# A change to a kernel

A Trainium2 kernel in raw Bass. Each change is traced through the code before it is run; then its result is given, and at the end why.

## The inputs

From the reference program:

~~~python
kernel_name = 'mk_adaln_ffn_d2_seqx_r8_d9a4bb'
~~~

The reference program's inputs, by name, type and shape:

~~~text
x: float32 [16, 128, 128]
itok_B_0_8: int32 [16]
itok_B_0_15: int32 [16]
L0_cond_W1: float32 [10, 128, 32]
L0_cond_b1: float32 [10, 32]
L0_cond_W2: float32 [10, 32, 128]
L0_cond_b2: float32 [10, 128]
L0_cond_gamma: float32 [10, 128]
L0_cond_beta: float32 [10, 128]
L0_ffn_wqkv: float32 [2, 128, 1536]
L0_ffn_q_scale: float32 [2, 64]
L0_ffn_k_scale: float32 [2, 64]
L0_ffn_wo: float32 [2, 512, 128]
L0_ffn_ln_g: float32 [2, 128]
L0_ffn_ln_b: float32 [2, 128]
L0_ffn_w1: float32 [2, 128, 682]
L0_ffn_b1: float32 [2, 682]
L0_ffn_w2: float32 [2, 341, 128]
L0_ffn_b2: float32 [2, 128]
L1_cond_weights: float32 [16, 128, 128]
L1_cond_b: float32 [16, 128]
L1_ffn_W_fc: float32 [512, 128]
L1_ffn_ln_w: float32 [512]
L1_ffn_ln_b: float32 [512]
L1_ffn_W_proj: float32 [128, 512]
~~~

## The kernel

This version passes the check below. Parts that the changes do not touch are left out, as marked.

~~~python
from contextlib import ExitStack
import numpy as np
import concourse.bass as bass
from concourse import mybir
F32 = mybir.dt.float32
BF16 = mybir.dt.bfloat16
I32 = mybir.dt.int32
F32R = mybir.dt.float32r
ACT = mybir.ActivationFunctionType
ALU = mybir.AluOpType
AX = mybir.AxisListType
P = 128
SEQS, TOK, DIM = 16, 128, 128
HALF = DIM // 2
HEADS, HD = 8, 64
INNER = HEADS * HD
DEPTH = 2
HID = int(DIM * 4 * 2 / 3)
NCH = 3
CH = -(-HID // NCH)
CHUNKS = [(c * CH, min(CH, HID - c * CH)) for c in range(NCH)]
ADIM = 32
FC = 512
W2_AT, GAMMA_AT, BETA_AT, B1_AT, COND = ADIM, ADIM + DIM, ADIM + DIM + 1, ADIM + DIM + 2, ADIM + DIM + 3
GSEQ = 4
GROUPS = SEQS // GSEQ
GTOK = GSEQ * TOK
SKEW = 130
WINDOW = 64
QK_SCALE = 8.0
LN_EPS = 1e-5
RSQRT_MAGIC = float(0x5F3759DF)
NEWTON = 3
RSQRT_OPS = 1 + 3 * NEWTON
class Chain:
    def __init__(self, eng, sem, base):
        self.eng, self.sem, self.base, self.n = eng, sem, base, 0
    def add(self, instruction):
        instruction.then_inc(self.sem, 1)
        self.n += 1
    def wait(self, upto=None):
        self.eng.wait_ge(self.sem, self.base + (self.n if upto is None else upto))
def rsqrt(vec, chain, x, y, t, between=iter(())):
    def wait():
        upto = chain.n
        next(between, None)
        chain.wait(upto)
    chain.add(vec.tensor_scalar(y.bitcast(I32), x.bitcast(I32), -0.5, RSQRT_MAGIC, ALU.mult, ALU.add))
    for _ in range(NEWTON):
# ... lines 50 to 52 left out
        chain.add(vec.scalar_tensor_tensor(out=t, in0=t, scalar=-0.5, in1=x, op0=ALU.mult, op1=ALU.mult))
        wait()
        chain.add(vec.scalar_tensor_tensor(out=y, in0=t, scalar=1.5, in1=y, op0=ALU.add, op1=ALU.mult))
    chain.wait()
def product(pe, out, left, right):
    (lh, ll), (rh, rl) = left, right
    pe.matmul(out, lh, rh, start=True, stop=False)
    pe.matmul(out, lh, rl, start=False, stop=False)
    return pe.matmul(out, ll, rh, start=False, stop=True)
def at_least(eng, sem, value):
    if not isinstance(value, int) or value > 0:
        eng.wait_ge(sem, value)
class StageSemaphores:
    def __init__(self, nc, ctx):
        self.nc, self.ctx, self.made = nc, ctx, {}
    def __call__(self, name):
        if name not in self.made:
            self.made[name] = self.ctx.enter_context(self.nc.semaphore(name))
        return self.made[name]
    def clear(self, eng):
        for made in self.made.values():
            eng.sem_clear(made)
class Memory:
    def __init__(self, nc, ctx):
        def sb(name, shape, dt=F32):
            return ctx.enter_context(nc.sbuf_tensor(name, shape, dt))
        self.bank = ctx.enter_context(nc.psum_tensor("bank", [P, 8, 512], F32))
# ... lines 80 to 91 left out
        self.mv = sb("mv", [P, SEQS, 2])
        self.ve = sb("ve", [P, SEQS])
        self.rstd = sb("rstd", [P, SEQS])
# ... lines 95 to 97 left out
        self.cwc = sb("cwc", [P, SEQS, DIM + 1])
        self.wqkv = sb("wqkv", [P, DEPTH, 3 * INNER])
        self.wqkv2 = [sb(f"wqkv_{k}", [P, DEPTH, 3 * INNER], F32R) for k in ("hi", "lo")]
        self.wo = sb("wo", [P, DEPTH, INNER // P, DIM])
        self.w1 = sb("w1", [P, DEPTH, 2 * HID])
        self.w1s = [sb(f"w1_{k}", [P, DEPTH, 2 * HID], F32R) for k in ("hi", "lo")]
# ... lines 104 to 111 left out
        self.wfT = sb("wfT", [P, FC], F32R)
# ... lines 113 to 116 left out
def prepare_and_adapt(nc, m, a, upcoming):
    with ExitStack() as ctx:
        sem = lambda name: ctx.enter_context(nc.semaphore(name))
        sb = lambda name, shape: ctx.enter_context(nc.sbuf_tensor(name, shape, F32))
# ... lines 121 to 134 left out
        mv = sb("c_mv", [P, SEQS, 2])
        ve = sb("c_ve", [P, SEQS])
        rstd = sb("c_rstd", [P, SEQS])
        tmp = sb("c_tmp", [P, SEQS])
        PX, PH, PA, PN = 0, 2, 4, 6
        block = ctx.enter_context(nc.Block())
        def load_cond(eng, g, j):
            s = GSEQ * g + j
            lang = eng.value_load(m.idx[0:1, 0, s:s + 1], min_val=0, max_val=9)
            eng.dma_start(m.cond[:, s:s + 1, :], a["cond"][bass.ds(lang, 1), :, :].rearrange("o p n -> p o n"))\
                .then_inc(cond_loaded[g][j // 2], 16)
        def to_residual(scale_bias, g):
            for j in range(GSEQ):
                s = GSEQ * g + j
                for k in range(2):
                    rows = slice(k * HALF, (k + 1) * HALF)
                    last = scale_bias(m.res[rows, s, k:k + TOK], m.bank[rows, PN + g % 2, j * P:(j + 1) * P],
                                      m.cond[rows, s, GAMMA_AT:GAMMA_AT + 1], m.cond[rows, s, BETA_AT:BETA_AT + 1])
            return last
        @block.sync
        def _(sp):
            sp.dma_start(m.idx[:, :, :], a["idx"].rearrange("k (o s) -> o k s", o=1)).then_inc(idx_loaded, 16)
            sp.dma_start(m.ident[:, :], a["ident"]).then_inc(const_loaded, 16)
            sp.wait_ge(idx_loaded, 16)
            for g in range(GROUPS):
                for j in range(2):
                    load_cond(sp, g, j)
            sp.dma_start(m.wqkv[:, :, :], a["wqkv"].rearrange("l p n -> p l n")).then_inc(qkv_loaded, 16)
            for dst, name in ((m.mask[:, :], "mask"), (m.rope[:, :, :, :], "rope")):
                sp.dma_start(dst, a[name]).then_inc(table_loaded, 16)
            sp.dma_start(m.qks[:, :, :, :].rearrange("p l t d -> p (l t d)"),
                         a["qks"].partition_broadcast(P)).then_inc(table_loaded, 16)
            sp.dma_start(m.w1[:, :, :], a["w1"].rearrange("l p n -> p l n")).then_inc(w1_loaded, 16)
            for k, name in enumerate(("ln_g0", "ln_b0", "b2")):
                sp.dma_start(m.cols[:, k, :], a[name].rearrange("l p -> p l"),
                             allow_slow_non_contiguous=True).then_inc(w1_loaded, 16)
            for c, (at, n) in enumerate(CHUNKS):
                for half in range(2):
                    sp.dma_start(m.b1[0:n, :, half * NCH + c],
                                 a["b1"][:, half * HID + at:half * HID + at + n].rearrange("l p -> p l"),
                                 allow_slow_non_contiguous=True).then_inc(w1_loaded, 16)
            sp.dma_start(m.wo[:, :, :, :], a["wo"].rearrange("l (c p) n -> p l c n", p=P)).then_inc(rest_loaded, 16)
            for c, (at, n) in enumerate(CHUNKS):
                sp.dma_start(m.w2[0:n, :, c, :], a["w2"][:, at:at + n, :].rearrange("l p n -> p l n"))\
                    .then_inc(rest_loaded, 16)
            for k, name in enumerate(("ln_w", "ln_b")):
                sp.dma_start(m.ln1[:, k, :], a[name].rearrange("(c p) -> p c", p=P),
                             allow_slow_non_contiguous=True).then_inc(rest_loaded, 16)
            sp.wait_ge(rest_loaded, 16 * (3 + NCH))
        @block.gpsimd
        def _(pool):
            pool.memset(m.ones[:, :], 1.0).then_inc(filled, 1)
            pool.wait_ge(idx_loaded, 16)
            for g in range(GROUPS):
                for j in range(2, GSEQ):
                    load_cond(pool, g, j)
                if g == 0:
                    pool.wait_ge(filled, 1)
                    pool.memset(m.res[:, :, :], 0.0).then_inc(filled, 1)
            for layer in range(DEPTH):
                pool.wait_ge(split, layer + 1)
                at_least(pool, split_lo, layer)
                pool.tensor_tensor(m.wqkv2[1][:, layer, :], m.wqkv[:, layer, :],
                                   m.wqkv2[0][:, layer, :].bitcast(F32), ALU.subtract).then_inc(split_lo, 1)
            for layer in range(DEPTH):
                pool.wait_ge(w1_hi, layer + 1)
                pool.wait_ge(split_lo, DEPTH + layer)
                pool.tensor_tensor(m.w1s[1][:, layer, :], m.w1[:, layer, :], m.w1s[0][:, layer, :].bitcast(F32),
                                   ALU.subtract).then_inc(split_lo, 1)
            pool.wait_ge(split_lo, 2 * DEPTH)
            Attention.first_step(upcoming.gpsimd(pool))
        @block.tensor
        def _(pe):
            def turn_x(g):
                pe.wait_ge(x_loaded[g], 16)
                at_least(pe, xt_sb, g - 1)
                for j in range(GSEQ):
                    mm = pe.transpose(m.bank[:, PX + g % 2, j * P:(j + 1) * P], m.x_in[:, GSEQ * g + j, :],
                                      m.ident[:, :])
                mm.then_inc(xt_mm, 1)
            def down_project(g):
                pe.wait_ge(xt_sb, g + 1)
                for loaded in cond_loaded[g]:
                    pe.wait_ge(loaded, 16 * GSEQ // 2)
                at_least(pe, h1_sb, g - 1)
                for j in range(GSEQ):
                    mm = pe.matmul(m.bank[0:ADIM, PH + g % 2, j * P:(j + 1) * P], m.cond[:, GSEQ * g + j, 0:ADIM],
                                   m.xT[:, GSEQ * g + j, :], start=True, stop=True)
                mm.then_inc(h1_mm, 1)
            def up_project(g):
                pe.wait_ge(h1_sb, g + 1)
                at_least(pe, sum_sb, g - 1)
                for j in range(GSEQ):
                    mm = pe.matmul(m.bank[:, PA + g % 2, j * P:(j + 1) * P], h1[:, g % 2, j, :],
                                   m.cond[0:ADIM + 1, GSEQ * g + j, W2_AT:W2_AT + DIM], start=True, stop=True)
                mm.then_inc(ad_mm, 1)
            def turn_back(g):
                pe.wait_ge(xn_sb, g + 1)
                at_least(pe, res_sb, g - 1)
                for j in range(GSEQ):
                    mm = pe.transpose(m.bank[:, PN + g % 2, j * P:(j + 1) * P], xr[:, GSEQ * g + j, :],
                                      m.ident[:, :])
                mm.then_inc(xn_mm, 1)
# ... lines 238 to 241 left out
            pe.wait_ge(sums, 2)
            pe.matmul(m.bank[:, PN, 0:2], m.ones[:, :], m.absum[:, :], start=True, stop=True).then_inc(sum_all, 1)
            down_project(0)
            turn_x(2)
# ... lines 246 to 276 left out
        def _(act):
            for g in range(GROUPS):
                act.dma_start(m.x_in[:, GSEQ * g:GSEQ * (g + 1), :],
                              a["x"][GSEQ * g:GSEQ * (g + 1), :, :].rearrange("s t d -> t s d"))\
                    .then_inc(x_loaded[g], 16)
            act.dma_start(m.wf[:, 0, :].rearrange("p (c n) -> p c n", c=4),
                          a["W_fc"].rearrange("(c p) n -> p c n", p=P)).then_inc(tern_loaded, 16)
            act.dma_start(m.wf[:, 1, :], a["W_proj"]).then_inc(tern_loaded, 16)
            def copy_x(g):
                act.wait_ge(xt_mm, g + 1)
                act.copy(m.xT[:, GSEQ * g:GSEQ * (g + 1), :].rearrange("p s t -> p (s t)"),
                         m.bank[:, PX + g % 2, :]).then_inc(xt_sb, 1)
            def relu(g):
                act.wait_ge(h1_mm, g + 1)
                at_least(act, ad_mm, g - 1)
                for j in range(GSEQ):
                    last = act.activation(h1[0:ADIM, g % 2, j, :], m.bank[0:ADIM, PH + g % 2, j * P:(j + 1) * P],
                                          ACT.Relu, bias=m.cond[0:ADIM, GSEQ * g + j, B1_AT:B1_AT + 1])
                last.then_inc(h1_sb, 1)
            def residual_of(g):
                act.wait_ge(xn_mm, g + 1)
                to_residual(lambda dst, src, gamma, beta: act.activation(dst, src, ACT.Identity, scale=gamma,
                                                                         bias=beta), g).then_inc(res_sb, 1)
            copy_x(0)
            copy_x(1)
            relu(0)
            copy_x(2)
            relu(1)
            copy_x(3)
            relu(2)
            relu(3)
            act.wait_ge(qkv_loaded, 16)
            for layer in range(DEPTH):
                act.copy(m.wqkv2[0][:, layer, :], m.wqkv[:, layer, :]).then_inc(split, 1)
            act.wait_ge(turned, 1)
            act.copy(m.wfT[:, :], m.bank[:, PX, :])
            act.copy(m.wpT[:, :, :].rearrange("p c n -> p (c n)"), m.bank[:, PX + 1, :])
            act.wait_ge(filled, 2)
            residual_of(0)
            act.wait_ge(res_sb, 1)
            upcoming.split_hi(act)
            act.wait_ge(res_sb, 2)
            residual_of(2)
            for layer in range(DEPTH):
                act.wait_ge(scaled, layer + 1)
                act.copy(m.w1s[0][:, layer, :], m.w1[:, layer, :]).then_inc(w1_hi, 1)
            Attention.first_step(upcoming.scalar(act))
        @block.vector
        def _(dve):
# ... lines 326 to 342 left out
            for k in range(2):
                last = vec.scalar_tensor_tensor(out=m.wf[:, k, :], in0=m.wf[:, k, :], scalar=m.thr[:, k:k + 1],
                                                in1=m.wneg[:, k, :], op0=ALU.is_gt, op1=ALU.subtract)
            last.then_inc(ternary, 1)
            norm_chain = Chain(dve, stat_steps, 0)
            def add_adapter(g):
                dve.wait_ge(ad_mm, g + 1)
                s = slice(GSEQ * g, GSEQ * (g + 1))
                vec.tensor_tensor(xr[:, s, :].rearrange("p s t -> p (s t)"), m.bank[:, PA + g % 2, :],
                                  m.x_in[:, s, :].rearrange("p s t -> p (s t)"), ALU.add).then_inc(sum_sb, 1)
                dve.wait_ge(sum_sb, g + 1)
                row_stats(vec, norm_chain, xr[:, s, :], stats[:, s, :])
            def normalise(g):
                s = slice(GSEQ * g, GSEQ * (g + 2))
                inverse_deviation(vec, norm_chain, stats[:, s, :], mv[:, s, :], ve[:, s], rstd[:, s], tmp[:, s],
                                  DIM)
                for h in (g, g + 1):
                    for t in range(GSEQ * h, GSEQ * (h + 1)):
                        last = vec.tensor_scalar(xr[:, t, :], xr[:, t, :], mv[:, t, 0:1], rstd[:, t:t + 1],
                                                 ALU.subtract, ALU.mult)
                    last.then_inc(xn_sb, 1)
            def residual_of(g):
                dve.wait_ge(xn_mm, g + 1)
                dve.wait_ge(res_sb, g)
                to_residual(lambda dst, src, gamma, beta: vec.tensor_scalar(dst, src, gamma, beta,
                                                                            ALU.mult, ALU.add), g)\
                    .then_inc(res_sb, 1)
# ... lines 370 to 379 left out
            for layer in range(DEPTH):
                for k in range(2):
                    vec.tensor_tensor(m.tab[:, layer, k, :, :], m.rope[:, k, :, :], m.qks[:, layer, :, :],
                                      ALU.mult).then_inc(tables, 1)
            upcoming.split_lo(dve)
            residual_of(1)
            dve.wait_ge(b1_mm, 1)
            for layer in range(DEPTH):
                vec.tensor_scalar(m.w1[:, layer, :], m.w1[:, layer, :], m.cols[:, 0, layer:layer + 1],
                                  None, ALU.mult).then_inc(scaled, 1)
                for k in range(2 * NCH):
                    n = CHUNKS[k % NCH][1]
# ... lines 392 to 397 left out
def row_stats(vec, chain, rows, stats):
    for j in range(rows.shape[1]):
        chain.add(vec.bn_stats(stats[:, j, :], rows[:, j, :]))
def inverse_deviation(vec, chain, stats, mv, ve, rstd, tmp, width, between=iter(())):
    chain.wait()
    (me, qe), (mo, qo) = ((stats[:, :, 3 * k + 1], stats[:, :, 3 * k + 2]) for k in range(2))
    mean = mv[:, :, 0]
    chain.add(vec.tensor_tensor(mean, me, mo, ALU.add))
    chain.add(vec.tensor_tensor(tmp, me, mo, ALU.subtract))
    chain.add(vec.tensor_tensor(ve, qe, qo, ALU.add))
    upto = chain.n
    next(between, None)
    chain.wait(upto)
    chain.add(vec.tensor_scalar(mean, mean, 0.5, None, ALU.mult))
    chain.add(vec.scalar_tensor_tensor(out=tmp, in0=tmp, scalar=0.25, in1=tmp, op0=ALU.mult, op1=ALU.mult))
    chain.add(vec.tensor_scalar(ve, ve, 1.0 / width, LN_EPS, ALU.mult, ALU.add))
    upto = chain.n
    next(between, None)
    chain.wait(upto)
    chain.add(vec.tensor_tensor(ve, ve, tmp, ALU.add))
    upto = chain.n
    next(between, None)
    chain.wait(upto)
    rsqrt(vec, chain, ve, rstd, tmp, between)
def group_rows(m, bank):
    return m.bank[:, bank, :].rearrange("p (s d) -> p s d", s=GSEQ)
def turn_rows(pe, m, g, bank):
    for j in range(GSEQ):
        mm = pe.transpose(m.bank[:, bank, j * P:(j + 1) * P], m.res[:, GSEQ * g + j, 0:TOK], m.ident[:, :])
    return mm
def pair_deviation(vec, chain, m, g, between=iter(())):
    s = slice(GSEQ * g, GSEQ * (g + 2))
    inverse_deviation(vec, chain, m.stats[:, s, :], m.mv[:, s, :], m.ve[:, s], m.rstd[:, s], m.tmp[:, s], DIM,
                      between)
def normalise_rows(vec, m, g, bank):
    for j in range(GSEQ):
        s = GSEQ * g + j
        last = vec.tensor_scalar(m.hn[:, s, :], group_rows(m, bank)[:, j, :], m.mv[:, s, 0:1], m.rstd[:, s:s + 1],
                                 ALU.subtract, ALU.mult)
    return last
class AttentionBuffers:
    def __init__(self, nc, ctx):
        def sb(name, shape, dt=F32):
            return ctx.enter_context(nc.sbuf_tensor(name, shape, dt))
        self.hf, self.hv = ([sb(f"{name}_{k}", [P, TOK], F32R) for k in ("hi", "lo")] for name in ("hf", "hv"))
        self.v = sb("v", [P, INNER])
        self.sq, self.ta, self.tb, self.rot = (sb(name, [P, 2 * HEADS, HD]) for name in ("sq", "ta", "tb", "rot"))
        self.ssq, self.ny, self.nt, self.inv = (sb(name, [P, 2 * HEADS]) for name in ("ssq", "ny", "nt", "inv"))
        self.qkT = sb("qkT", [P, 2, 4, TOK])
        self.oT = sb("oT", [P, 4, TOK])
        self.scale, self.mx, self.shift = (sb(name, [P, 2, 4]) for name in ("scale", "mx", "shift"))
        self.prob, self.pT = (sb(name, [P, HEADS, TOK]) for name in ("prob", "pT"))
        self.total, self.tinv = (sb(name, [P, HEADS]) for name in ("total", "tinv"))
class Attention:
    def __init__(self, nc, ctx, m, buf, layer):
        sem = lambda name: ctx.enter_context(nc.semaphore(f"{name}{layer}"))
# ... lines 454 to 465 left out
        scale, mx, shift, prob, pT, total, tinv = (buf.scale, buf.mx, buf.shift, buf.prob, buf.pT, buf.total,
                                                   buf.tinv)
        QK, PV, PS, PT, PO = 0, 2, 3, 5, 7
        norm_n = 2 + 3 * NEWTON
        norm_step = [sem(f"norm_step{k}_") for k in range(norm_n)]
        def residual(s):
            return m.res[:, bass.ds(s, 1), 0:TOK].rearrange("p o t -> p (o t)")
        def split_hi(act):
            act.copy(hf[0][:, :], m.res[:, 0, 0:TOK]).then_inc(front_hi, 1)
        def split_lo(dve):
            dve.wait_ge(front_hi, 1)
            nc.vector.tensor_tensor(hf[1][:, :], m.res[:, 0, 0:TOK], hf[0][:, :].bitcast(F32), ALU.subtract)\
                .then_inc(front_staged, 1)
# ... lines 479 to 543 left out
        def scalar(act):
            def exps(heads):
                for h in heads:
                    last = act.activation(prob[:, h, :], m.bank[:, PS + h // 4, (h % 4) * P:(h % 4 + 1) * P],
                                          ACT.Exp, bias=shift[:, h // 4, h % 4:h % 4 + 1],
                                          scale=scale[:, h // 4, h % 4:h % 4 + 1], accum_out=total[:, h:h + 1])
                return last
            def leading(s, part, last_use, made):
                at_least(act, last_use, s)
                act.copy(part[:, :], residual(s)).then_inc(made, 1)
            def step(i, front, middle, current, back):
                if back:
                    at_least(act, out_mm, i - 1)
                    for half in range(2):
                        act.wait_ge(probT_mm, 2 * i - 1 + half)
                        act.copy(pT[:, 4 * half:4 * half + 4, :].rearrange("p h t -> p (h t)"),
                                 m.bank[:, PT + half, :]).then_inc(probT_sb, 1)
                if current:
                    act.wait_ge(shift_ready, i + 1)
# ... lines 563 to 585 left out
            return step
        def gpsimd(pool):
            def step(i, front, middle, current, back):
                if middle:
                    pool.wait_ge(norm_ready, i + 2)
                    pool.wait_ge(pool_steps, 2 * i + 4)
                    pool.tensor_tensor(rot[:, HEADS:, :], rot[:, HEADS:, :],
                                       inv[:, HEADS:].unsqueeze(2).broadcast_to([P, HEADS, HD]), ALU.mult).then_inc(rotated, 1)
                if current:
                    for half in range(2):
# ... lines 596 to 607 left out
        def vector(dve):
            vec = nc.vector
            def remainder(s, parts, hi_made, made):
                dve.wait_ge(hi_made, s + 1)
                vec.tensor_tensor(parts[1][:, :], residual(s), parts[0][:, :].bitcast(F32), ALU.subtract)\
                    .then_inc(made, 1)
            def rotate(n):
                return vec.tensor_tensor(
                    (ta, tb)[n][:, :, :].rearrange("p (k h) d -> p k h d", k=2),
                    m.bank[:, QK:QK + 2, :].rearrange("p k (h d) -> p k h d", d=HD),
                    m.tab[:, layer, n, :, :].unsqueeze(2).broadcast_to([P, 2, HEADS, HD]), ALU.mult)
            def invert(s, half):
                heads = slice(4 * half, 4 * half + 4)
                dve.wait_ge(prob_sb, 2 * s + 1 + half)
                at_least(dve, prob_ok, 2 * s - 1 + half)
                vec.reciprocal(tinv[:, heads], total[:, heads]).then_inc(inv_ready, 1)
# ... lines 624 to 645 left out
            def add_output(s, k):
                dve.wait_ge(y_mm, s + 1)
                rows = slice(k * HALF, (k + 1) * HALF)
                r = m.res[rows, bass.ds(s, 1), k:k + TOK].rearrange("p o t -> p (o t)")
                return vec.tensor_tensor(r, m.bank[rows, PO, 0:TOK], r, ALU.add)
            def step(i, front, middle, current, back):
# ... lines 652 to 668 left out
                if current:
                    vec.tensor_scalar(scale[:, :, :], inv[:, 0:HEADS].rearrange("p (c r) -> p r c", r=2),
                                      QK_SCALE, None, ALU.mult).then_inc(max_steps, 1)
                if middle:
                    norm(i + 1, 4)
                if current:
                    dve.wait_ge(max_steps, 2 * i + 2)
                    vec.scalar_tensor_tensor(out=shift[:, :, :], in0=mx[:, :, :], scalar=-1.0, in1=scale[:, :, :],
                                             op0=ALU.mult, op1=ALU.mult).then_inc(shift_ready, 1)
                if middle:
                    norm(i + 1, 5)
# ... lines 680 to 722 left out
    def first_step(step):
        step(-2, True, False, False, False)
    @staticmethod
    def later_steps(eng, step):
        for i in range(-1, 2):
            step(i, True, i >= -1, i >= 0, i >= 1)
        with eng.Fori(2, SEQS - 3) as i:
            step(i, True, True, True, True)
        for i in range(SEQS - 3, SEQS + 1):
            step(i, i < SEQS - 2, i < SEQS - 1, i < SEQS, True)
# ... lines 733 to 735 left out
            def _(sp):
                if self.layer > 0:
                    idle_sems.clear(sp)
                else:
                    with sp.Fori(0, SEQS) as s:
                        subject = sp.value_load(m.idx[0:1, 1, bass.ds(s, 1)], min_val=0, max_val=15)
                        sp.dma_start(m.cwc[:, bass.ds(s, 1), :],
                                     a["cwc"][bass.ds(subject, 1), :, :].rearrange("o p n -> p o n"))\
                            .then_inc(self.map_loaded, 16)
                    sp.wait_ge(self.map_loaded, 16 * SEQS)
            @block.tensor
            def _(pe):
                self.later_steps(pe, self.tensor(pe))
            @block.scalar
            def _(act):
                self.later_steps(act, self.scalar(act))
            @block.gpsimd
            def _(pool):
                self.later_steps(pool, self.gpsimd(pool))
            @block.vector
            def _(dve):
                self.later_steps(dve, self.vector(dve))
def add_x(eng, m, g):
    seqs = slice(GSEQ * g, GSEQ * (g + 1))
    for k in range(2):
        rows = slice(k * HALF, (k + 1) * HALF)
        last = eng.tensor_tensor(m.x1T[rows, seqs, :], m.res[rows, seqs, k:k + TOK], m.xT[rows, seqs, :], ALU.add)
    return last
def gated_ffn(nc, m, layer, sem, upcoming):
    with ExitStack() as ctx:
        sb = lambda name, shape, dt=F32: ctx.enter_context(nc.sbuf_tensor(f"{name}{layer}", shape, dt))
        rows_mm, norm_ok, turn_mm, turn_hi, turn_lo, up_mm, gelu_sb, gate_sb = (
            sem(s) for s in ("f_rows_mm", "f_norm_ok", "f_turn_mm", "f_turn_hi", "f_turn_lo",
                             "f_up_mm", "f_gelu_sb", "f_gate_sb"))
        down_mm, res_ok, x1_ok, steps_sem = (sem(s) for s in ("f_down_mm", "f_res_ok", "f_x1_ok", "f_steps"))
        hT = [sb(f"f_hT_{k}", [P, 2, GTOK], F32R) for k in ("hi", "lo")]
        gelu = sb("f_gelu", [CH, 2, GTOK])
        u = sb("f_u", [CH, 2, NCH, GTOK])
        PR, PT, PU, PD = {2: 0, 3: 7}, 1, (2, 4), (6, 7)
        block = ctx.enter_context(nc.Block())
        @block.gpsimd
        def _(pool):
            if upcoming:
                Attention.first_step(upcoming.gpsimd(pool))
            if layer + 1 == DEPTH:
                for g in range(GROUPS - 1):
                    pool.wait_ge(res_ok, g + 1)
                    at_least(pool, x1_ok, g)
                    add_x(pool, m, g).then_inc(x1_ok, 1)
        @block.tensor
        def _(pe):
            def turn(g):
                at_least(pe, norm_ok, g - 1)
                at_least(pe, turn_lo, g)
                for j in range(GSEQ):
                    mm = pe.transpose(m.bank[:, PT, j * P:(j + 1) * P], m.hn[:, GSEQ * g + j, :], m.ident[:, :])
                mm.then_inc(turn_mm, 1)
            def up(g, c):
                n_chunk = NCH * g + c
                pe.wait_ge(turn_lo, g + 1)
                at_least(pe, gate_sb, n_chunk - 1)
                at, n = CHUNKS[c]
                for half in range(2):
                    cols = slice(half * HID + at, half * HID + at + n)
                    mm = product(pe, m.bank[0:n, PU[n_chunk % 2] + half, :],
                                 [w[:, layer, cols] for w in m.w1s], [h[:, g % 2, :] for h in hT])
                mm.then_inc(up_mm, 1)
            def down(g):
                if g == 1:
                    pe.wait_ge(norm_ok, 2)
                at_least(pe, res_ok, g - 1)
                for c, (at, n) in enumerate(CHUNKS):
                    pe.wait_ge(gate_sb, NCH * g + c + 1)
                    mm = pe.matmul(m.bank[:, PD[g % 2], :], m.w2[0:n, layer, c, :], u[0:n, g % 2, c, :],
                                   start=(c == 0), stop=(c == NCH - 1))
                mm.then_inc(down_mm, 1)
            turn(0)
            for g in PR:
                turn_rows(pe, m, g, PR[g]).then_inc(rows_mm, 1)
            for g in range(GROUPS):
                up(g, 0)
                if g > 0:
                    down(g - 1)
                if g + 1 < GROUPS:
                    turn(g + 1)
                elif upcoming:
                    Attention.first_step(upcoming.tensor(pe))
                for c in range(1, NCH):
                    up(g, c)
            down(GROUPS - 1)
        @block.scalar
        def _(act):
            def leading(g):
                act.wait_ge(turn_mm, g + 1)
                at_least(act, up_mm, NCH * (g - 1))
                act.copy(hT[0][:, g % 2, :], m.bank[:, PT, :]).then_inc(turn_hi, 1)
            leading(0)
            for g in range(GROUPS):
                for c, (_, n) in enumerate(CHUNKS):
                    if upcoming and g == GROUPS - 1 and c == 0:
                        act.wait_ge(res_ok, 1)
                        upcoming.split_hi(act)
                    n_chunk = NCH * g + c
                    act.wait_ge(up_mm, n_chunk + 1)
                    at_least(act, gate_sb, n_chunk - 1)
                    act.activation(gelu[0:n, n_chunk % 2, :], m.bank[0:n, PU[n_chunk % 2] + 1, :], ACT.Gelu,
                                   bias=m.b1eff[0:n, layer, NCH + c:NCH + c + 1]).then_inc(gelu_sb, 1)
                    if c == 0 and g + 1 < GROUPS:
                        leading(g + 1)
            if upcoming:
                Attention.first_step(upcoming.scalar(act))
        @block.vector
        def _(dve):
            vec = nc.vector
            def remainder(g):
                dve.wait_ge(turn_hi, g + 1)
                vec.tensor_tensor(hT[1][:, g % 2, :], m.bank[:, PT, :], hT[0][:, g % 2, :].bitcast(F32),
                                  ALU.subtract).then_inc(turn_lo, 1)
            def add_output(g):
                dve.wait_ge(down_mm, g + 1)
                for k in range(2):
                    rows = slice(k * HALF, (k + 1) * HALF)
                    r = m.res[rows, GSEQ * g:GSEQ * (g + 1), k:k + TOK]
                    last = vec.scalar_tensor_tensor(
                        out=r, in0=m.bank[rows, PD[g % 2], :].rearrange("p (s t) -> p s t", s=GSEQ),
                        scalar=m.cols[rows, 2, layer:layer + 1], in1=r, op0=ALU.add, op1=ALU.add)
                last.then_inc(res_ok, 1)
            def gates(g):
                for c, (_, n) in enumerate(CHUNKS):
                    n_chunk = NCH * g + c
                    dve.wait_ge(gelu_sb, n_chunk + 1)
                    at_least(dve, down_mm, g - 1)
                    vec.scalar_tensor_tensor(out=u[0:n, g % 2, c, :], in0=m.bank[0:n, PU[n_chunk % 2], :],
                                             scalar=m.b1eff[0:n, layer, c:c + 1], in1=gelu[0:n, n_chunk % 2, :],
                                             op0=ALU.add, op1=ALU.mult).then_inc(gate_sb, 1)
                    if c == 0 and g + 1 < GROUPS:
                        remainder(g + 1)
                    yield
            chain = Chain(dve, steps_sem, 0)
            remainder(0)
            for g in PR:
                dve.wait_ge(rows_mm, g - 1)
                row_stats(vec, chain, group_rows(m, PR[g]), m.stats[:, GSEQ * g:GSEQ * (g + 1), :])
            first = gates(0)
            next(first)
            pair_deviation(vec, chain, m, 2, first)
            for g in PR:
                normalise_rows(vec, m, g, PR[g]).then_inc(norm_ok, 1)
            for g in range(1, GROUPS - 1):
                for _ in gates(g):
                    pass
                add_output(g - 1)
            if upcoming:
                upcoming.split_lo(dve)
            last = gates(GROUPS - 1)
            next(last)
            add_output(GROUPS - 2)
            for _ in last:
                pass
            if upcoming:
                Attention.first_step(upcoming.vector(dve))
            add_output(GROUPS - 1)
def ternary_mlp(nc, m, a, out):
    with ExitStack() as ctx:
        sem = lambda name: ctx.enter_context(nc.semaphore(name))
        sb = lambda name, shape, dt=F32: ctx.enter_context(nc.sbuf_tensor(name, shape, dt))
        x1_ok, cond_mm, cond_hi, cond_lo, fc_mm, gelu_sb, norm_dve, coef_ready, norm_act = (
            sem(s) for s in ("l_x1_ok", "l_cond_mm", "l_cond_hi", "l_cond_lo", "l_fc_mm",
                             "l_gelu_sb", "l_norm_dve", "l_coef_ready", "l_norm_act"))
        turn_mm, turn_sb, proj_mm, sum_ok, back_mm, back_sb, steps_sem = (
            sem(s) for s in ("l_turn_mm", "l_turn_sb", "l_proj_mm", "l_sum_ok", "l_back_mm", "l_back_sb",
                             "l_steps"))
        stored = [sem(f"l_stored{half}") for half in range(2)]
        cT = [sb(f"l_cT_{k}", [P, 2, GSEQ, TOK], F32R) for k in ("hi", "lo")]
        gl = sb("l_gl", [P, SEQS, FC])
        gT = sb("l_gT", [P, 2, FC // P, GTOK])
        oT = sb("l_oT", [P, 2, GTOK])
        o = sb("l_o", [P, 2, GTOK])
        stats = sb("l_stats", [P, SEQS, 6])
        mv = sb("l_mv", [P, SEQS, 2])
        ve = sb("l_ve", [P, SEQS])
        rstd = sb("l_rstd", [P, SEQS])
        tmp = sb("l_tmp", [P, SEQS])
        offset = sb("l_offset", [P, SEQS])
        last_group = GROUPS - 1
        PC, PF, PT, PP, PB = (0, 7), (1, 2), (3, 4), (5, 0), 6
        block = ctx.enter_context(nc.Block())
        def seqs(g):
            return slice(GSEQ * g, GSEQ * (g + 1))
        @block.sync
        def _(sp):
            for g in range(GROUPS):
                sp.wait_ge(back_sb, g + 1)
                sp.dma_start(out[seqs(g), :, :].rearrange("s t d -> t s d"),
                             o[:, g % 2, :].rearrange("p (s d) -> p s d", s=GSEQ)).then_inc(stored[g % 2], 16)
            for half in stored:
                sp.wait_ge(half, 16 * GROUPS // 2)
        @block.tensor
        def _(pe):
            def up(g):
                if g == last_group:
                    pe.wait_ge(x1_ok, 1)
                at_least(pe, cond_lo, g - 1)
                for j in range(GSEQ):
                    mm = pe.matmul(m.bank[:, PC[g % 2], j * P:(j + 1) * P], m.cwc[:, GSEQ * g + j, 0:DIM],
                                   m.x1T[:, GSEQ * g + j, :], start=True, stop=True)
                mm.then_inc(cond_mm, 1)
            def fc(g):
                pe.wait_ge(cond_lo, g + 1)
                for j in range(GSEQ):
                    at_least(pe, gelu_sb, GSEQ * g + j - 1)
                    pe.matmul(m.bank[:, PF[j % 2], :], cT[0][:, g % 2, j, :], m.wfT[:, :], start=True, stop=False)
                    pe.matmul(m.bank[:, PF[j % 2], :], cT[1][:, g % 2, j, :], m.wfT[:, :], start=False, stop=True)\
                        .then_inc(fc_mm, 1)
            def turn(g, c):
                pe.wait_ge(norm_dve, g + 1)
                at_least(pe, norm_act, g)
                at_least(pe, turn_sb, 4 * g + c - 1)
                for j in range(GSEQ):
                    mm = pe.transpose(m.bank[:, PT[c % 2], j * P:(j + 1) * P],
                                      gl[:, GSEQ * g + j, c * P:(c + 1) * P], m.ident[:, :])
                mm.then_inc(turn_mm, 1)
            def down(g, c):
                if c == 0:
                    at_least(pe, sum_ok, g - 1)
                pe.wait_ge(turn_sb, 4 * g + c + 1)
                mm = pe.matmul(m.bank[:, PP[g % 2], :], m.wpT[:, c, :], gT[:, g % 2, c, :],
                               start=(c == 0), stop=(c == 3))
                if c == 3:
                    mm.then_inc(proj_mm, 1)
            def back(g):
                pe.wait_ge(sum_ok, g + 1)
                at_least(pe, back_sb, g)
                for j in range(GSEQ):
                    mm = pe.transpose(m.bank[:, PB, j * P:(j + 1) * P], oT[:, g % 2, j * P:(j + 1) * P],
                                      m.ident[:, :])
                mm.then_inc(back_mm, 1)
            up(0)
            up(1)
            fc(0)
            up(2)
            fc(1)
            up(3)
            fc(2)
            fc(3)
            for c in range(4):
                turn(0, c)
            for c in range(4):
                down(0, c)
            for c in range(4):
                turn(1, c)
            for g in range(1, GROUPS):
                for c in range(4):
                    if g < last_group:
                        turn(g + 1, c)
                    down(g, c)
                    if c == 0:
                        back(g - 1)
            back(last_group)
        @block.scalar
        def _(act):
            def leading(g):
                act.wait_ge(cond_mm, g + 1)
                at_least(act, fc_mm, GSEQ * (g - 1))
                for j in range(GSEQ):
                    last = act.activation(cT[0][:, g % 2, j, :], m.bank[:, PC[g % 2], j * P:(j + 1) * P],
                                          ACT.Identity, bias=m.cwc[:, GSEQ * g + j, DIM:DIM + 1])
                last.then_inc(cond_hi, 1)
            def gelu(g):
                for j in range(GSEQ):
                    act.wait_ge(fc_mm, GSEQ * g + j + 1)
                    act.activation(gl[:, GSEQ * g + j, :], m.bank[:, PF[j % 2], :], ACT.Gelu).then_inc(gelu_sb, 1)
            def scaled(g, c):
                act.wait_ge(turn_mm, 4 * g + c + 1)
                if c == 0:
                    at_least(act, proj_mm, g - 1)
                act.activation(gT[:, g % 2, c, :], m.bank[:, PT[c % 2], :], ACT.Identity,
                               scale=m.ln1[:, 0, c:c + 1], bias=m.ln1[:, 1, c:c + 1]).then_inc(turn_sb, 1)
            def output(g):
                act.wait_ge(back_mm, g + 1)
                at_least(act, stored[g % 2], 16 * (g // 2))
                act.copy(o[:, g % 2, :], m.bank[:, PB, :]).then_inc(back_sb, 1)
            leading(0)
            leading(1)
            gelu(0)
            leading(2)
            gelu(1)
            leading(3)
            gelu(2)
            gelu(3)
            for g in range(GROUPS):
                for c in range(4):
                    scaled(g, c)
                    if c == 1 and g > 1:
                        output(g - 2)
                if g < last_group:
                    act.wait_ge(coef_ready, g + 1)
                    for s in range(GSEQ * (g + 1) + GSEQ // 2, GSEQ * (g + 2)):
                        last = act.activation(gl[:, s, :], gl[:, s, :], ACT.Identity,
                                              scale=rstd[:, s:s + 1], bias=offset[:, s:s + 1])
                    last.then_inc(norm_act, 1)
            output(last_group - 1)
            output(last_group)
        @block.vector
        def _(dve):
            vec = nc.vector
            chain = Chain(dve, steps_sem, 0)
            def remainder(g):
                dve.wait_ge(cond_hi, g + 1)
                for j in range(GSEQ):
                    last = vec.scalar_tensor_tensor(
                        out=cT[1][:, g % 2, j, :], in0=m.bank[:, PC[g % 2], j * P:(j + 1) * P],
                        scalar=m.cwc[:, GSEQ * g + j, DIM:DIM + 1], in1=cT[0][:, g % 2, j, :].bitcast(F32),
                        op0=ALU.add, op1=ALU.subtract)
                last.then_inc(cond_lo, 1)
            def statistics(g):
                for s in range(GSEQ * g, GSEQ * (g + 1)):
                    dve.wait_ge(gelu_sb, s + 1)
                    row_stats(vec, chain, gl[:, s:s + 1, :], stats[:, s:s + 1, :])
                    yield
            def coefficients(g, between=iter(())):
                s = seqs(g)
                inverse_deviation(vec, chain, stats[:, s, :], mv[:, s, :], ve[:, s], rstd[:, s], tmp[:, s], FC,
                                  between)
                if g > 0:
                    vec.scalar_tensor_tensor(out=offset[:, s], in0=mv[:, s, 0], scalar=-1.0, in1=rstd[:, s],
                                             op0=ALU.mult, op1=ALU.mult).then_inc(coef_ready, 1)
            def normalise(g, count=GSEQ):
                for s in range(GSEQ * g, GSEQ * g + count):
                    last = vec.tensor_scalar(gl[:, s, :], gl[:, s, :], mv[:, s, 0:1], rstd[:, s:s + 1],
                                             ALU.subtract, ALU.mult)
                last.then_inc(norm_dve, 1)
            def add_projection(g):
                dve.wait_ge(proj_mm, g + 1)
                at_least(dve, back_mm, g - 1)
                vec.tensor_tensor(oT[:, g % 2, :], m.bank[:, PP[g % 2], :],
                                  m.x1T[:, seqs(g), :].rearrange("p s t -> p (s t)"), ALU.add).then_inc(sum_ok, 1)
            add_x(vec, m, last_group).then_inc(x1_ok, 1)
            remainder(0)
            remainder(1)
            for _ in statistics(0):
                pass
            remainder(2)
            def statistics_and_remainder():
                yield from statistics(1)
                yield remainder(3)
            coefficients(0, statistics_and_remainder())
            normalise(0)
            coefficients(1, statistics(2))
            normalise(1, GSEQ // 2)
            coefficients(2, statistics(3))
            normalise(2, GSEQ // 2)
            add_projection(0)
            coefficients(3)
            normalise(3, GSEQ // 2)
            for g in range(1, GROUPS):
                add_projection(g)
def program(nc, a, out):
    with ExitStack() as ctx:
        m = Memory(nc, ctx)
        ffn_sems = StageSemaphores(nc, ctx)
        with ExitStack() as layers:
            buf = AttentionBuffers(nc, layers)
            attentions = [Attention(nc, layers, m, buf, layer) for layer in range(DEPTH)]
            prepare_and_adapt(nc, m, a, attentions[0])
            for layer in range(DEPTH):
                attentions[layer].run(nc, m, a, ffn_sems)
                gated_ffn(nc, m, layer, ffn_sems, attentions[layer + 1] if layer + 1 < DEPTH else None)
        ternary_mlp(nc, m, a, out)
def shape_constants():
    i, j = np.arange(TOK)[:, None], np.arange(TOK)[None, :]
    masked = (i < j) | (i > j + WINDOW)
    mask = np.where(masked, -1e30, 0.0).astype(np.float32)
    half = np.arange(0, HD, 2, dtype=np.float32)
    inv_freq = (1.0 / np.float32(10000.0) ** (half / HD)).astype(np.float32)
    t = np.arange(TOK, dtype=np.float32)
    freqs = (t[:, None] * inv_freq[None, :]).astype(np.float32)
    base = ((half + 0.4 * HD) / (1.4 * HD)).astype(np.float32)
    power = ((t - TOK // 2) / float(WINDOW // 2)).astype(np.float32)
    xpos = (base[None, :] ** power[:, None]).astype(np.float32)
    two = lambda z: np.concatenate([z, z], axis=-1)
# ... lines 1117 to 1124 left out
def kernel(**inputs):
# ... lines 1126 to 1129 left out
    cond[:, :, 0:ADIM] = x["L0_cond_W1"]
    cond[:, 0:ADIM, W2_AT:W2_AT + DIM] = x["L0_cond_W2"]
    cond[:, ADIM, W2_AT:W2_AT + DIM] = x["L0_cond_b2"]
    cond[:, :, GAMMA_AT] = x["L0_cond_gamma"]
    cond[:, :, BETA_AT] = x["L0_cond_beta"]
    cond[:, 0:ADIM, B1_AT] = x["L0_cond_b1"]
    arrays = {
        "x": x["x"], "idx": np.stack([x["itok_B_0_8"], x["itok_B_0_15"]]), "cond": cond,
        "cwc": np.concatenate([x["L1_cond_weights"], x["L1_cond_b"][:, :, None]], axis=2),
        "wqkv": x["L0_ffn_wqkv"], "wo": x["L0_ffn_wo"], "w1": x["L0_ffn_w1"], "w2": x["L0_ffn_w2"],
        "b1": x["L0_ffn_b1"], "b2": x["L0_ffn_b2"], "ln_g0": x["L0_ffn_ln_g"], "ln_b0": x["L0_ffn_ln_b"],
# ... lines 1141 to 1143 left out
    arrays |= shape_constants()
    nc = bacc.Bacc("TRN2", target_bir_lowering=False, num_devices=1)
    feed, aps = {}, {}
    for name, value in arrays.items():
        value = np.ascontiguousarray(value)
        feed[f"in_{name}"] = value
        aps[name] = nc.dram_tensor(f"in_{name}", value.shape, mybir.dt.from_np(value.dtype),
                                   kind="ExternalInput").ap()
    out = nc.dram_tensor("out_0", (SEQS, TOK, DIM), F32, kind="ExternalOutput").ap()
# ... lines 1153 to 1155 left out
~~~

## The check

Each version is built for the chip and then run in the instruction-level simulator with its race detector on. The run must end, and the outputs must be finite and agree with the reference within bounds. A version can fail by a data race, a semaphore race, a deadlock, NaN or inf, wrong values, a read of memory that it has not written, or a refusal by the build. The simulator fills memory that was never written with NaN and refuses most reads of bytes that still belong to an earlier tile.

## Change 1, to the kernel above

~~~diff
--- before.py
+++ after.py
@@ -899,26 +899,28 @@
     with ExitStack() as ctx:
         sem = lambda name: ctx.enter_context(nc.semaphore(name))
         sb = lambda name, shape, dt=F32: ctx.enter_context(nc.sbuf_tensor(name, shape, dt))
-        x1_ok, cond_mm, cond_hi, cond_lo, fc_mm, gelu_sb, norm_dve, coef_ready, norm_act = (
+        x1_ok, cond_mm, cond_hi, cond_lo, fc_mm, gelu_sb, norm_dve, norm_pool = (
             sem(s) for s in ("l_x1_ok", "l_cond_mm", "l_cond_hi", "l_cond_lo", "l_fc_mm",
-                             "l_gelu_sb", "l_norm_dve", "l_coef_ready", "l_norm_act"))
+                             "l_gelu_sb", "l_norm_dve", "l_norm_pool"))
         turn_mm, turn_sb, proj_mm, sum_ok, back_mm, back_sb, steps_sem = (
             sem(s) for s in ("l_turn_mm", "l_turn_sb", "l_proj_mm", "l_sum_ok", "l_back_mm", "l_back_sb",
                              "l_steps"))
         stored = [sem(f"l_stored{half}") for half in range(2)]
-        cT = [sb(f"l_cT_{k}", [P, 2, GSEQ, TOK], F32R) for k in ("hi", "lo")]
+        cT = [sb(f"l_cT_{k}", [P, SEQS, TOK], F32R) for k in ("hi", "lo")]
         gl = sb("l_gl", [P, SEQS, FC])
         gT = sb("l_gT", [P, 2, FC // P, GTOK])
         oT = sb("l_oT", [P, 2, GTOK])
-        o = sb("l_o", [P, 2, GTOK])
+        o = gl[:, 0:2, :]
         stats = sb("l_stats", [P, SEQS, 6])
         mv = sb("l_mv", [P, SEQS, 2])
         ve = sb("l_ve", [P, SEQS])
         rstd = sb("l_rstd", [P, SEQS])
         tmp = sb("l_tmp", [P, SEQS])
-        offset = sb("l_offset", [P, SEQS])
         last_group = GROUPS - 1
-        PC, PF, PT, PP, PB = (0, 7), (1, 2), (3, 4), (5, 0), 6
+        POOL_ROWS = GSEQ // 2
+        coefficient_steps = []
+        PC, PF = (0, 7, 3, 4), (1, 2, 5, 6)
+        PT, PP, PB = (3, 4), (5, 0), 6
         block = ctx.enter_context(nc.Block())
         def seqs(g):
             return slice(GSEQ * g, GSEQ * (g + 1))
@@ -935,21 +937,21 @@
             def up(g):
                 if g == last_group:
                     pe.wait_ge(x1_ok, 1)
-                at_least(pe, cond_lo, g - 1)
                 for j in range(GSEQ):
-                    mm = pe.matmul(m.bank[:, PC[g % 2], j * P:(j + 1) * P], m.cwc[:, GSEQ * g + j, 0:DIM],
+                    mm = pe.matmul(m.bank[:, PC[g], j * P:(j + 1) * P], m.cwc[:, GSEQ * g + j, 0:DIM],
                                    m.x1T[:, GSEQ * g + j, :], start=True, stop=True)
                 mm.then_inc(cond_mm, 1)
             def fc(g):
-                pe.wait_ge(cond_lo, g + 1)
-                for j in range(GSEQ):
-                    at_least(pe, gelu_sb, GSEQ * g + j - 1)
-                    pe.matmul(m.bank[:, PF[j % 2], :], cT[0][:, g % 2, j, :], m.wfT[:, :], start=True, stop=False)
-                    pe.matmul(m.bank[:, PF[j % 2], :], cT[1][:, g % 2, j, :], m.wfT[:, :], start=False, stop=True)\
+                for s in range(GSEQ * g, GSEQ * (g + 1)):
+                    pe.wait_ge(cond_lo, s + 1)
+                    at_least(pe, gelu_sb, s + 1 - len(PF))
+                    bank = m.bank[:, PF[s % len(PF)], :]
+                    pe.matmul(bank, cT[0][:, s, :], m.wfT[:, :], start=True, stop=False)
+                    pe.matmul(bank, cT[1][:, s, :], m.wfT[:, :], start=False, stop=True)\
                         .then_inc(fc_mm, 1)
             def turn(g, c):
                 pe.wait_ge(norm_dve, g + 1)
-                at_least(pe, norm_act, g)
+                pe.wait_ge(norm_pool, g + 1)
                 at_least(pe, turn_sb, 4 * g + c - 1)
                 for j in range(GSEQ):
                     mm = pe.transpose(m.bank[:, PT[c % 2], j * P:(j + 1) * P],
@@ -970,16 +972,13 @@
                     mm = pe.transpose(m.bank[:, PB, j * P:(j + 1) * P], oT[:, g % 2, j * P:(j + 1) * P],
                                       m.ident[:, :])
                 mm.then_inc(back_mm, 1)
-            up(0)
-            up(1)
-            fc(0)
-            up(2)
-            fc(1)
-            up(3)
-            fc(2)
-            fc(3)
+            for g in range(GROUPS):
+                up(g)
+            for g in range(GROUPS):
+                fc(g)
             for c in range(4):
                 turn(0, c)
+            pe.wait_ge(gelu_sb, SEQS)
             for c in range(4):
                 down(0, c)
             for c in range(4):
@@ -996,15 +995,15 @@
         def _(act):
             def leading(g):
                 act.wait_ge(cond_mm, g + 1)
-                at_least(act, fc_mm, GSEQ * (g - 1))
                 for j in range(GSEQ):
-                    last = act.activation(cT[0][:, g % 2, j, :], m.bank[:, PC[g % 2], j * P:(j + 1) * P],
-                                          ACT.Identity, bias=m.cwc[:, GSEQ * g + j, DIM:DIM + 1])
+                    s = GSEQ * g + j
+                    last = act.activation(cT[0][:, s, :], m.bank[:, PC[g], j * P:(j + 1) * P], ACT.Identity,
+                                          bias=m.cwc[:, s, DIM:DIM + 1])
                 last.then_inc(cond_hi, 1)
             def gelu(g):
                 for j in range(GSEQ):
                     act.wait_ge(fc_mm, GSEQ * g + j + 1)
-                    act.activation(gl[:, GSEQ * g + j, :], m.bank[:, PF[j % 2], :], ACT.Gelu).then_inc(gelu_sb, 1)
+                    act.activation(gl[:, GSEQ * g + j, :], m.bank[:, PF[j % len(PF)], :], ACT.Gelu).then_inc(gelu_sb, 1)
             def scaled(g, c):
                 act.wait_ge(turn_mm, 4 * g + c + 1)
                 if c == 0:
@@ -1028,12 +1027,6 @@
                     scaled(g, c)
                     if c == 1 and g > 1:
                         output(g - 2)
-                if g < last_group:
-                    act.wait_ge(coef_ready, g + 1)
-                    for s in range(GSEQ * (g + 1) + GSEQ // 2, GSEQ * (g + 2)):
-                        last = act.activation(gl[:, s, :], gl[:, s, :], ACT.Identity,
-                                              scale=rstd[:, s:s + 1], bias=offset[:, s:s + 1])
-                    last.then_inc(norm_act, 1)
             output(last_group - 1)
             output(last_group)
         @block.vector
@@ -1043,11 +1036,11 @@
             def remainder(g):
                 dve.wait_ge(cond_hi, g + 1)
                 for j in range(GSEQ):
-                    last = vec.scalar_tensor_tensor(
-                        out=cT[1][:, g % 2, j, :], in0=m.bank[:, PC[g % 2], j * P:(j + 1) * P],
-                        scalar=m.cwc[:, GSEQ * g + j, DIM:DIM + 1], in1=cT[0][:, g % 2, j, :].bitcast(F32),
-                        op0=ALU.add, op1=ALU.subtract)
-                last.then_inc(cond_lo, 1)
+                    s = GSEQ * g + j
+                    vec.scalar_tensor_tensor(
+                        out=cT[1][:, s, :], in0=m.bank[:, PC[g], j * P:(j + 1) * P],
+                        scalar=m.cwc[:, s, DIM:DIM + 1], in1=cT[0][:, s, :].bitcast(F32),
+                        op0=ALU.add, op1=ALU.subtract).then_inc(cond_lo, 1)
             def statistics(g):
                 for s in range(GSEQ * g, GSEQ * (g + 1)):
                     dve.wait_ge(gelu_sb, s + 1)
@@ -1057,11 +1050,9 @@
                 s = seqs(g)
                 inverse_deviation(vec, chain, stats[:, s, :], mv[:, s, :], ve[:, s], rstd[:, s], tmp[:, s], FC,
                                   between)
-                if g > 0:
-                    vec.scalar_tensor_tensor(out=offset[:, s], in0=mv[:, s, 0], scalar=-1.0, in1=rstd[:, s],
-                                             op0=ALU.mult, op1=ALU.mult).then_inc(coef_ready, 1)
-            def normalise(g, count=GSEQ):
-                for s in range(GSEQ * g, GSEQ * g + count):
+                coefficient_steps.append(chain.n)
+            def normalise(g):
+                for s in range(GSEQ * g + POOL_ROWS, GSEQ * (g + 1)):
                     last = vec.tensor_scalar(gl[:, s, :], gl[:, s, :], mv[:, s, 0:1], rstd[:, s:s + 1],
                                              ALU.subtract, ALU.mult)
                 last.then_inc(norm_dve, 1)
@@ -1082,14 +1073,22 @@
             coefficients(0, statistics_and_remainder())
             normalise(0)
             coefficients(1, statistics(2))
-            normalise(1, GSEQ // 2)
+            normalise(1)
             coefficients(2, statistics(3))
-            normalise(2, GSEQ // 2)
+            normalise(2)
+            coefficients(3)
+            normalise(3)
             add_projection(0)
-            coefficients(3)
-            normalise(3, GSEQ // 2)
             for g in range(1, GROUPS):
                 add_projection(g)
+        @block.gpsimd
+        def _(pool):
+            for g in range(GROUPS):
+                pool.wait_ge(steps_sem, coefficient_steps[g])
+                for s in range(GSEQ * g, GSEQ * g + POOL_ROWS):
+                    last = pool.tensor_scalar(gl[:, s, :], gl[:, s, :], mv[:, s, 0:1], rstd[:, s:s + 1],
+                                              ALU.subtract, ALU.mult)
+                last.then_inc(norm_pool, 1)
 def program(nc, a, out):
     with ExitStack() as ctx:
         m = Memory(nc, ctx)
~~~

### Trace

1. The hunks, in order.
- Hunk 1: `coef_ready`, `norm_act` and `offset` go, `norm_pool` comes. `cT` becomes [P, 16, 128]. `o` becomes `gl[:, 0:2, :]`. PC = (0, 7, 3, 4), PF = (1, 2, 5, 6), PT = (3, 4), PP = (5, 0), PB = 6.
- Hunk 2 (PE): `up` writes `PC[g]` without the `cond_lo` wait. `fc` waits `cond_lo >= s + 1` and `gelu_sb >= s - 3`, and writes `PF[s % 4]`. `turn` waits `norm_pool >= g + 1`.
- Hunk 3 (PE order): all `up`, all `fc`, `turn(0, c)` for c = 0..3, a wait `gelu_sb >= 16`, then `down(0, c)`.
- Hunk 4 (ACT): `leading` loses its `fc_mm` wait and uses `cT[0][:, s, :]`, `PC[g]`. `gelu` reads `PF[j % 4]`.
- Hunk 5 (ACT): the normalising block goes, with its `coef_ready` wait and `norm_act` increment.
- Hunk 6 (DVE): `remainder` increments `cond_lo` once per sequence.
- Hunk 7 (DVE): `coefficients` records `chain.n`. `normalise` covers rows 4g+2 and 4g+3.
- Hunk 8: `add_projection(0)` moves after `normalise(3)`. A Pool block normalises rows 4g and 4g+1.

2. Bank of `fc` against the bank of `gelu`. PE writes `PF[s % 4]` with s = 4g + j, ACT reads `PF[j % 4]`: s = 0 gives bank 1, s = 6 bank 5, s = 15 bank 6, on both sides. Reuse: s = 4 waits `gelu_sb >= 1`, the gelu of s = 0, and s = 15 waits for 12, the gelu of s = 11. The indices agree.

3. Does `fc` collide with DVE on the PC banks? `fc(s = 0)` writes bank 1 while `remainder(0)` still reads bank 0, so the banks differ. ACT reads `PC[g]` before DVE does, through `dve.wait_ge(cond_hi, g + 1)`. `cT[0][:, s]` is written before `cond_hi`, hence before `cond_lo >= s + 1`. Each of the 16 slots is written once, which is why the dropped `fc_mm` wait is no longer needed.

4. Banks 3 and 4 serve as PC[2], PC[3] and as PT. `turn(0, 0)` writes bank 3 and `turn(0, 1)` bank 4. On PE they follow `fc(3)`, whose last wait is `cond_lo >= 16`, raised by the last read of bank 4 in `remainder(3)`. ACT's reads precede that through `cond_hi`. That wait covers both banks.

5. The PE order of the first turns, unchanged apart from the added wait. `turn(0, 2)` waits `at_least(pe, turn_sb, 1)` and `turn(0, 3)` waits for 2. These come from `scaled(0, 0)` and `scaled(0, 1)`, which need only `turn_mm` 1 and 2. ACT issues `scaled(0, 0)` after `gelu(3)`, which needs `fc_mm >= 16`, available earlier. No cycle forms there.

6. Bank 5 is PF[2] and PP[0]; bank 6 is PF[3] and PB; bank 0 is PC[0] and PP[1]. `pe.wait_ge(gelu_sb, SEQS)` stands before `down(0, 0)`, `down(1, c)` and `back(0)`, so banks 5 and 6 are free. Bank 0 was last read by `remainder(0)`, covered by `cond_lo >= 4` in `fc(0)`. All three reuses are ordered.

7. Deadlock across PE, ACT and DVE in the front part. ACT order: `leading(0)`, `leading(1)`, `gelu(0)`, `leading(2)`, `gelu(1)`, `leading(3)`, `gelu(2)`, `gelu(3)`. PE issues `up(3)` after `x1_ok >= 1`, raised by `add_x`, the first DVE call. DVE runs `remainder(0)`, `remainder(1)`, `statistics(0)` (needs `gelu_sb` 4), `remainder(2)` (needs `leading(2)`, which follows `gelu(0)`). `gelu(1)` needs `fc(1)`, which needs `cond_lo` 8. `remainder(3)` is the fifth item of `between` in `coefficients(0)`: three `next` calls in `inverse_deviation`, at least one printed `wait()` per Newton trip, so at least six calls reach it. Lines 50 to 52 of `rsqrt` are left out. `leading(3)` follows `gelu(1)` and needs nothing of `remainder(3)`. Every wait is reachable.

8. Moved `add_projection(0)`. `normalise(3)` needs `statistics(3)` only. `turn(1, c)` needs `norm_dve >= 2`, and `back(0)` needs `sum_ok >= 1`, which needs `proj_mm >= 1` from `down(0, 3)`. DVE reaches `add_projection(0)` without any `turn`, so no cycle appears.

9. The Pool block. `coefficient_steps` is filled while the vector body is traced, and that body stands before the gpsimd body. All Pool operands (`gl`, `mv`, `rstd`) are in SBUF, as needed, since the Trainium skill, GPSIMD Engine Reference, denies Pool any PSUM access. Pool waits `steps_sem >= coefficient_steps[g]`, the chain count after the last `rstd` write. That count includes the `bn_stats` reads of group g, each behind `gelu_sb >= s + 1`. Later DVE chain work writes other columns of `mv`, `rstd` and reads other rows of `gl`. The two Pool instructions per group write different rows, and groups are disjoint. `norm_pool` is raised by the second one only; every core handles its own partitions of both, in order. `norm_pool` reaches 4, the most that `turn(3, c)` asks.

10. The alias `o = gl[:, 0:2, :]`. Shape [P, 2, 512], equal to GTOK = FC = 512. Do the writes of `output` overrun live rows 0 and 1 of `gl`? `output(0)` waits `back_mm >= 1`. `back(0)` waits `sum_ok >= 1`, behind `proj_mm >= 1`, behind `turn_sb >= 4`, behind `turn_mm >= 4`, raised by the last transpose of `turn(0, 3)`. The Trainium skill, TensorE: Matmul & The Clock Gate, states that matmuls complete in program order, so all reads of rows 0 to 3 are done. Pool's writes precede `turn(0, 0)` through `norm_pool >= 1`. `output(1)` writes row 1 after `back_mm >= 2`; `output(2)` and `output(3)` wait `stored >= 16`. Later turns read rows 4 to 15. The store slices `o[:, g % 2, :]` after `back_sb >= g + 1`. The alias holds.

11. Values. Pool applies (x − mean)·rstd to rows 4g, 4g+1 and DVE to rows 4g+2, 4g+3, so each row is normalised once, group 0 included. `turn(g, c)` waits for both halves.

12. Space. `cT` grows from 2 × 4096 to 2 × 8192 bytes per partition, +8192. `o` frees 4096 and `offset` 64, net +4032 bytes. Most of `Memory.__init__` is left out, so the total cannot be formed. The alias offsets half the growth.

13. Removed block. ACT no longer writes `gl` after `gelu`; its `coef_ready` wait guarded only those writes. `scaled(g, c)` keeps `turn_mm` and `proj_mm`, and `output` keeps its two waits.

14. Weighing. No printed line gives a race, a cycle or a wrong index. The riskiest new accesses are `output` writing into `gl` rows 0 and 1, closed by `act.wait_ge(back_mm, g + 1)`, and `down(0, 0)` on bank 5, closed by `pe.wait_ge(gelu_sb, SEQS)`. The open item is the SBUF total of step 12, which would show as a refusal by the build. The forecast is a pass.

Verdict before the run: it passes the check (chance of passing: 76 in 100).

### Result

The version passed the check.

## Why change 1 passed

A near version failed with a data race:

~~~text
PsumBankConflict: PSUM bank conflict (core 0): DVE READ(bank) and the earlier Activation READ(bank) both use PSUM bank 0, partitions 0-31, and nothing orders them: the earlier instruction is Activation instruction #564 and engine DVE is only synchronized with Activation instructions through #561.
Prior Instruction I-3863 : ACT Activation out=[dt.float32r@l_cT_hi_set+384:[[2048, 128], [1, 128]]] in=[dt.float32@bank_set+384:[[4096, 128], [1, 128]], dt.float32@cwc_set+515:[[2064, 128], [1, 1]], 1, 0] func=ActivationFunctionType.Identity  update:S[l_cond_hi]++1
[cut]
~~~

From that version to this one:

~~~diff
--- before.py
+++ after.py
@@ -998,6 +998,7 @@
                 for j in range(GSEQ):
                     s = GSEQ * g + j
-                    act.activation(cT[0][:, s, :], m.bank[:, PC[g], j * P:(j + 1) * P], ACT.Identity,
-                                   bias=m.cwc[:, s, DIM:DIM + 1]).then_inc(cond_hi, 1)
+                    last = act.activation(cT[0][:, s, :], m.bank[:, PC[g], j * P:(j + 1) * P], ACT.Identity,
+                                          bias=m.cwc[:, s, DIM:DIM + 1])
+                last.then_inc(cond_hi, 1)
             def gelu(g):
                 for j in range(GSEQ):
@@ -1034,7 +1035,7 @@
             chain = Chain(dve, steps_sem, 0)
             def remainder(g):
+                dve.wait_ge(cond_hi, g + 1)
                 for j in range(GSEQ):
                     s = GSEQ * g + j
-                    dve.wait_ge(cond_hi, s + 1)
                     vec.scalar_tensor_tensor(
                         out=cT[1][:, s, :], in0=m.bank[:, PC[g], j * P:(j + 1) * P],
~~~

The fragile place is the bank `PC[g]`, read by ACT in `leading(g)` and by DVE in `remainder(g)`, four 128-column slices each. The change makes `cond_lo` count per sequence but keeps `cond_hi` per group: `last.then_inc(cond_hi, 1)` sits on the fourth activation, and `dve.wait_ge(cond_hi, g + 1)` precedes the first DVE read.

The deciding rule comes from the Trainium skill, PSUM — Partial Sum Buffer: two engines in one bank and quadrant at once collide, read against read included, even on disjoint columns. The message agrees.

The near version raised `cond_hi` after every activation and waited `dve.wait_ge(cond_hi, s + 1)`. I-3863 reads `bank_set+384`, which is 3 × 128, with bias `cwc_set+515`, which is 3 × 129 + 128, so it is s = 3 in bank 0. DVE was ordered only through #561, three before #564. The DVE instruction is cut from the message; it is likely the read for s = 0, columns 0 to 127.

The per-sequence `cond_lo` is safe because `fc` reads SBUF and writes PF = (1, 2, 5, 6), disjoint from PC = (0, 7, 3, 4). The pass is a simulator result; the chip was not run.

The trace in hindsight. Step 3 decided it by citing `dve.wait_ge(cond_hi, g + 1)`, though it did not note the single increment per group, and step 14 did not rank this risk.

Step 4, "whose last wait is `cond_lo >= 16`", is false: s = 15 then waits `gelu_sb >= 12`. The conclusion stands.

Step 13, "ACT no longer writes `gl` after `gelu`", is false: `output` writes rows 0 and 1 through `o`, which step 10 covers.

Step 12 rested on left-out lines; step 7 named some, but its count of at least six calls uses printed lines alone. The pass settles the SBUF fit (+4032 bytes). No step examined `up(2)` and `up(3)` writing banks 3 and 4 against the previous stage's use of them; the simulator reported no race there.

To carry over. When a change makes a semaphore count per slice instead of per group, check whether the engines on its two sides touch the same PSUM bank. If they do, the wait must cover the other engine's last access to that bank and quadrant that nothing else orders, reads on disjoint columns included.
